# A change to a kernel

A Trainium2 kernel in raw Bass. Each change is traced through the code before it is run; then its result is given, and at the end why.

## The inputs

The reference program's inputs, by name, type and shape:

~~~text
x: float32 [16, 256, 256]
ctx_1024: float32 [16, 120, 256]
mask_BxSxS2_ik1: int32 [16, 256, 120]
L0_xattn_Wq: float32 [256, 256]
L0_xattn_Wkv: float32 [256, 512]
L0_ffn_W1: float32 [8, 256, 1024]
L0_ffn_b1: float32 [8, 1024]
L0_ffn_W2: float32 [8, 1024, 256]
L0_ffn_b2: float32 [8, 256]
L0_ffn_gate_W: float32 [256, 8]
L0_ffn_shared_W: float32 [256, 256]
L0_ffn_shared_b: float32 [256]
L0_ffn_gamma: float32 [256]
L0_ffn_beta: float32 [256]
L1_xattn_Wq: float32 [256, 256]
L1_xattn_Wk: float32 [256, 256]
L1_xattn_Wv: float32 [256, 256]
L1_ffn_weight: float32 [256, 256]
L1_ffn_bias: float32 [256]
~~~

## The kernel

This version passes the check below. Parts that the changes do not touch are left out, as marked.

~~~python
from contextlib import ExitStack
import numpy as np
import concourse.bass as bass
from concourse import mybir
from concourse.bass import IndirectOffsetOnAxis
F32 = mybir.dt.float32
BF16 = mybir.dt.bfloat16
I32 = mybir.dt.int32
U32 = mybir.dt.uint32
ALU = mybir.AluOpType
ACT = mybir.ActivationFunctionType
AX = mybir.AxisListType
P = 128
B, S, D = 16, 256, 256
TOK = B * S
# ... lines 16 to 37 left out
def ge(eng, sem, value):
    if isinstance(value, int) and value <= 0:
        return
    eng.wait_ge(sem, value)
def ge_alone(eng, sem, value, met):
    if isinstance(value, int):
        ge(eng, sem, value)
        return
    eng.lower_val(value)
    eng.wait_ge(*met)
    eng.wait_ge(sem, value)
# ... lines 49 to 51 left out
        if debug is not None and name in debug:
# ... lines 53 to 89 left out
def attention_phase(nc, sem, ident, eps_c, shared, logits, w1_sb, s_w1, x, ctx, wq0, wkv0,
                    w1, gate_w, shared_w, shared_b, x2_d, xn2_d):
    st = ExitStack()
    with st:
# ... lines 94 to 188 left out
        def batches(eng, body):
            body(0)
            body(1)
            with eng.Fori(2, B - 2) as b:
                body(b)
            body(B - 2)
            body(B - 1)
        def exists(n, limit=TILES):
            return not isinstance(n, int) or 0 <= n < limit
        with nc.Block() as block:
            @block.sync
            def _(sp):
# ... lines 201 to 229 left out
                def body(b):
                    for u in range(2):
                        t = 2 * b + u
                        if exists(t - 2):
                            store_xn2(t - 2, u)
                        if exists(b + 2, B):
                            if u == 0:
                                load_x(b + 2)
                            else:
                                load_ctx(b + 2)
                        if exists(t - 1):
                            store_x2(t - 1, 1 - u)
                            if exists(t + 1):
                                load_residual(t + 1, 1 - u)
# ... lines 244 to 247 left out
                for u in range(2):
                    sp.wait_ge(s_x2st[u], 16 * B)
                    sp.wait_ge(s_xn2st[u], 16 * B)
            @block.gpsimd
            def _(pool):
# ... lines 253 to 309 left out
                def body(b):
                    if exists(b + 1, B):
                        ln1(b + 1)
                    if exists(2 * b - 1):
                        ln2(2 * b - 1)
                    if exists(b + 1, B):
                        key_blocks(b + 1)
                    ln2(2 * b)
# ... lines 318 to 320 left out
            def _(pe):
# ... lines 322 to 334 left out
                def project(b):
                    if isinstance(b, int) and b == 0:
# ... lines 337 to 356 left out
                def scores(u, h):
                    for r in range(2):
                        rows = slice(64 * r, 64 * r + 64)
                        i = pe.matmul(S_ps[h][:, r, 0:4 * CTX], qT[rows, h, u * P:(u + 1) * P],
                                      kbd[rows, h].rearrange("p j c -> p (j c)"),
# ... lines 362 to 383 left out
                def turn_xn2(t, u):
                    pe.wait_ge(s_xn2, t + 1)
                    if isinstance(t, int) and t == TILES - 1:
# ... lines 387 to 402 left out
                def body(b):
                    for u in range(2):
                        t = 2 * b + u
                        if u == 0:
                            pe.wait_ge(s_kbd, b + 1)
                            pe.wait_ge(s_q, b + 1)
                        else:
                            pe.wait_ge(s_v, b + 1)
                        scores(u, 0)
                        if exists(t - 1):
                            turn_probs(t - 1, 2)
                            turn_probs(t - 1, 3)
                            weigh(t - 1, 2)
                            weigh(t - 1, 3)
                        scores(u, 1)
                        if u == 0:
                            values(b, t)
                        elif exists(b + 1, B):
                            transposes_in(b + 1)
                        if exists(t - 1):
                            turn_back(t - 1)
                        turn_probs(t, 0)
                        turn_probs(t, 1)
                        if u == 1 and exists(b + 1, B):
                            project(b + 1)
                        if u == 0:
                            pe.wait_ge(s_v, b + 1)
                        ge(pe, s_oT, t)
                        weigh(t, 0)
                        if exists(t - 2):
                            if isinstance(b, int) and b == 1 and u == 0:
                                pe.wait_ge(s_wsg, 32)
                            turn_xn2(t - 2, u)
                        weigh(t, 1)
                        if exists(t - 2):
                            shared_gate(t - 2)
# ... lines 439 to 450 left out
            def _(dve):
# ... lines 452 to 510 left out
                def body(b):
                    for u in range(2):
                        t = 2 * b + u
                        if u == 0 and exists(b + 1, B):
                            stats1(b + 1)
                        less_max(t, 0)
                        if exists(t - 3):
                            keep_shared(t - 3)
                        if exists(t - 2):
                            normalise2(t - 2, u)
                        less_max(t, 1)
                        if u == 0 and exists(b + 1, B):
                            normalise1(b + 1)
                        if exists(t - 1):
                            combine(t - 1, 1 - u)
# ... lines 526 to 534 left out
            def _(act):
# ... lines 536 to 565 left out
                def exponents(t, h):
                    act.wait_ge(s_sub, 2 * t + h + 1)
                    act.activation(pr[h][:], pr[h][:], ACT.Exp, scale=DH ** -0.5
                                   ).then_inc(s_exp, 1)
# ... lines 570 to 587 left out
                def body(b):
                    for u in range(2):
                        t = 2 * b + u
                        if exists(t - 1):
                            keep_probs(t - 1, 2)
                            keep_probs(t - 1, 3)
                            keep_oT(t - 1)
                        exponents(t, 0)
                        if u == 0:
                            if exists(b + 1, B):
                                guess1(b + 1)
                            keep_values(b)
                        elif exists(b + 1, B):
                            keep_inputs(b + 1)
                        keep_probs(t, 0)
                        keep_probs(t, 1)
                        if u == 1 and exists(b + 1, B):
                            keep_projected(b + 1)
                        if exists(t - 2):
                            keep_xn2T(t - 2)
                        exponents(t, 1)
                        if exists(t - 1):
                            guess2(t - 1)
# ... lines 611 to 618 left out
def routing_phase(nc, sem, w2_sb, w2, s_w2, shared, logits, weights12, gather_idx,
                  scatter_idx, tile_expert, sh_d):
    st = ExitStack()
    with st:
# ... lines 623 to 680 left out
        with nc.Block() as block:
# ... lines 682 to 701 left out
            def _(dve):
# ... lines 703 to 776 left out
                with dve.Fori(0, TILES) as t:
# ... lines 778 to 813 left out
            def _(pe):
# ... lines 815 to 826 left out
                with pe.Fori(1, TILES - 1) as t:
# ... lines 828 to 844 left out
def expert_phase(nc, sem, ident, w1_sb, w2_sb, b1_bc, b2_bc, s_w1, s_w2, s_b12, b1, b2,
                 gather_idx, scatter_idx, tile_expert, xn2_d, y_d):
    st = ExitStack()
    with st:
# ... lines 849 to 878 left out
        def tiles(eng, body):
# ... lines 880 to 882 left out
            with eng.Fori(0, (NS - 5) // 2) as g:
# ... lines 884 to 887 left out
        with nc.Block() as block:
# ... lines 889 to 895 left out
            def _(pool):
# ... lines 897 to 913 left out
                def body(n, i, first, last):
                    if not (isinstance(n, int) and n >= NS - 2):
                        gather(n + 2, i)
                    if not first:
                        scatter(n - 1, 1 - i)
                    if last:
                        scatter(n, i)
# ... lines 921 to 924 left out
            def _(pe):
# ... lines 926 to 964 left out
                def body(n, i, first, last):
                    if first:
                        pe.wait_ge(s_w2, 16)
                    if not last:
                        e = expert_of(n + 1)
                        first_product(n + 1, 0, e)
                    turn_hidden(n, 0)
                    turn_hidden(n, 1)
                    if not last:
                        first_product(n + 1, 1, e)
                        if not (isinstance(n, int) and n == NS - 2):
                            turn_rows(n + 2, i)
                    second_product(n, expert_of(n))
                tiles(pe, body)
            @block.vector
            def _(dve):
# ... lines 981 to 991 left out
                def finish(n, i, e):
                    dve.wait_ge(s_y_p, n + 1)
                    ge(dve, s_y_st[i], 8 * (n - i))
                    dve.tensor_tensor(y[i][:], y_ps[:], b2_bc[:, bass.ds(e * D, D)], ALU.add
                                      ).then_inc(s_y, 1)
# ... lines 997 to 1003 left out
                def body(n, i, first, last):
                    keep_hiddenT(n, 0)
                    keep_hiddenT(n, 1)
                    if not last:
                        e = expert_of(n + 1)
                        bias_hidden(n + 1, 0, e)
                        bias_hidden(n + 1, 1, e)
                    finish(n, i, expert_of(n))
                tiles(dve, body)
            @block.scalar
            def _(act):
# ... lines 1015 to 1026 left out
                def body(n, i, first, last):
                    if not last:
                        gelu(n + 1, 0)
                        gelu(n + 1, 1)
                        if not (isinstance(n, int) and n == NS - 2):
                            keep_rowsT(n + 2)
                tiles(act, body)
def second_phase(nc, sem, ident, eps_c, weights12, x2_d, sh_d, y_d, ctx, mask, gamma, beta,
                 wq1, wk1, wv1, ffn_w, ffn_b, out):
    st = ExitStack()
    with st:
# ... lines 1038 to 1060 left out
        x3 = [sb(f"c_x3_{i}", T2) for i in range(2)]
# ... lines 1062 to 1076 left out
        x4 = [sb(f"c_x4_{i}", T2) for i in range(2)]
        xn4 = sb("c_xn4", T2)
# ... lines 1079 to 1086 left out
        xd = sb("c_xd", T2)
# ... lines 1088 to 1091 left out
        for n, cols in (("l", 2), ("r", 4)):
            ln[n] = dict(bn=sb(f"c_{n}bn", [P, cols, 6]), mv=sb(f"c_{n}mv", [P, cols, 2]),
                         y=sb(f"c_{n}y", [P, cols]), nt=sb(f"c_{n}nt", [P, cols, 2]),
                         nb=sb(f"c_{n}nb", [P, cols]),
                         s_y=sem(f"c_{n}_guess"), s_nt=sem(f"c_{n}_newton"))
        L, R = ln["l"], ln["r"]
        s_st = {g: sem(f"c_{g}_stats") for g in ("l", "x3", "x4")}
        s_n = {g: sem(f"c_{g}_normalised") for g in ("l", "x3", "x4")}
# ... lines 1100 to 1127 left out
        s_xnT_p = sem("c_xnT_psum")
        s_xnT = sem("c_xnT_ready")
        s_ctxT_p = sem("c_ctxT_psum")
        s_ctxT = sem("c_ctxT_ready")
        s_g_p = sem("c_g_psum")
        s_g = sem("c_g_ready")
        s_v_p = sem("c_v_psum")
        s_v = sem("c_v_ready")
        s_wT_p = sem("c_weightsT_psum")
        s_wT = sem("c_weightsT_ready")
        s_kq_p = sem("c_wkq_psum")
        s_kq = sem("c_wkq_ready")
        s_keep = sem("c_mask_keep")
        s_mb = sem("c_mask_bias")
        s_z_p = sem("c_z_psum")
        s_z1 = sem("c_z_kept")
        s_z2 = sem("c_z_masked")
        s_mx = sem("c_max_ready")
        s_e = sem("c_probs_ready")
        s_pT_p = sem("c_probsT_psum")
        s_pT = sem("c_probsT_ready")
        s_o_p = sem("c_attn_psum")
        s_rs = sem("c_rs_ready")
        s_x4 = sem("c_x4_ready")
        s_mv = sem("c_norms_cleared")
        s_am = sem("c_amax_ready")
        s_sc = sem("c_scale_ready")
        s_rsc = sem("c_rscale_ready")
        s_vq = sem("c_vq_ready")
        s_ex = sem("c_exponents")
        s_mg = sem("c_magic_ready")
        s_sq = sem("c_shifted_ready")
        s_rq = sem("c_rounded_ready")
        s_xd = sem("c_xd_ready")
        s_xdT_p = sem("c_xdT_psum")
        s_xdT = sem("c_xdT_ready")
        s_f_p = sem("c_ffn_psum")
        s_x4b = sem("c_x4_bias")
        s_o = sem("c_out_ready")
# ... lines 1167 to 1178 stand in the diff
        def block_maxima(dve, src, n):
            dve.tensor_reduce(am[:], src.rearrange("p u (g c) -> p (u g) c", c=BLK), AX.X,
                              ALU.max, apply_absolute_value=True).then_inc(s_am, 1)
        def scales(dve, n):
            dve.wait_ge(s_am, n + 1)
            ge(dve, s_xd, n)
            dve.tensor_scalar(sc[:], am[:], 1.0 / QMAX, TINY, ALU.mult, ALU.max
                              ).then_inc(s_sc, 1)
        def reciprocal_scales(dve, n):
            dve.wait_ge(s_sc, n + 1)
            dve.reciprocal(rsc[:], sc[:]).then_inc(s_rsc, 1)
        def blocks(a):
            return a[:].rearrange("p u (g c) -> p (u g) c", c=BLK)
        def per_block(a):
            return a[:].unsqueeze(2).broadcast_to([P, 2 * NB, BLK])
        def to_blocks(pool, src, n):
            pool.wait_ge(s_rsc, n + 1)
            ge(pool, s_sq, n)
            pool.tensor_tensor(blocks(vq), src, per_block(rsc), ALU.mult).then_inc(s_vq, 1)
        def exponents(dve, n):
            dve.wait_ge(s_vq, n + 1)
            dve.tensor_scalar(ex[:].bitcast(U32), vq[:].bitcast(U32), 0x7F800000, None,
                              ALU.bitwise_and).then_inc(s_ex, 1)
        def magic(dve, n):
            dve.wait_ge(s_ex, n + 1)
            dve.tensor_scalar(mg[:], ex[:], 1.0, ROUND3, ALU.max, ALU.mult).then_inc(s_mg, 1)
        def shift(dve, n):
            dve.wait_ge(s_mg, n + 1)
            dve.scalar_tensor_tensor(out=sq[:], in0=vq[:], scalar=TIE, in1=mg[:], op0=ALU.add,
                                     op1=ALU.add).then_inc(s_sq, 1)
        def shift_back(dve, n):
            dve.wait_ge(s_sq, n + 1)
            dve.tensor_tensor(rq[:], sq[:], mg[:], ALU.subtract).then_inc(s_rq, 1)
        def scale_back(dve, dst, n):
            dve.wait_ge(s_rq, n + 1)
            ge(dve, s_xdT_p, n)
            dve.tensor_tensor(blocks(dst), blocks(rq), per_block(sc), ALU.mult).then_inc(s_xd, 1)
        def stats(dve, g, col, of, src):
            for u in range(2):
                i = dve.bn_stats(g["bn"][:, col + u, :], src[:, u, :])
            i.then_inc(s_st[of], 1)
        def mean_var(dve, g, col, of, n):
            ge_alone(dve, s_st[of], 2 * n + 1, (s_vec, 48))
            for u in range(2):
                i = dve.bn_aggr(g["mv"][:, col + u, :], g["bn"][:, col + u, :])
            i.then_inc(s_st[of], 1)
# ... lines 1225 to 1229 left out
        def newton(pool, g, n):
# ... lines 1231 to 1234 left out
            pool.tensor_scalar(c, g["mv"][:, :, 1], EPS, -0.5, ALU.add, ALU.mult
                               ).then_inc(g["s_nt"], 1)
            pool.wait_ge(g["s_nt"], 5 * n + 1)
            pool.tensor_tensor(a, a, c, ALU.mult).then_inc(g["s_nt"], 1)
            ge_alone(pool, g["s_nt"], 5 * n + 2, (s_vec, 48))
            pool.tensor_scalar(a, a, 1.5, None, ALU.add).then_inc(g["s_nt"], 1)
            pool.wait_ge(g["s_nt"], 5 * n + 3)
            pool.tensor_tensor(a, a, g["y"][:], ALU.mult).then_inc(g["s_nt"], 1)
            pool.wait_ge(g["s_nt"], 5 * n + 4)
            pool.tensor_tensor(g["nb"][:], a, g["nb"][:], ALU.mult).then_inc(g["s_nt"], 1)
        def normalise(act, g, col, of, dst, src, n):
            act.wait_ge(g["s_nt"], 5 * n + 5)
            for u in range(2):
                i = act.activation(dst[:, u, :], src[:, u, :], ACT.Identity,
                                   bias=g["nb"][:, col + u:col + u + 1],
                                   scale=g["nt"][:, col + u, 0:1])
            i.then_inc(s_n[of], 1)
        with nc.Block() as block:
            @block.sync
            def _(sp):
                def rows(a, b):
                    return a[bass.ds(b * S, S), :].rearrange("(u p) d -> p u d", p=P)
                def load(n, i):
                    ge(sp, s_a2, n - 1)
                    sp.dma_start(yk[i][:].rearrange("p u k d -> p u (k d)"),
                                 y_d.rearrange("(t k) d -> t (k d)", k=2)[bass.ds(n * S, S), :]
                                 .rearrange("(u p) d -> p u d", p=P)).then_inc(s_yk[i], 16)
                    ge(sp, s_acc, n - 1)
                    sp.dma_start(sh[i][:], rows(sh_d, n)).then_inc(s_sh[i], 16)
                    ge(sp, s_x3, n - 1)
                    sp.dma_start(x2[i][:], rows(x2_d, n)).then_inc(s_x2[i], 16)
                def load_attention(n, i):
                    ge(sp, s_ctxT_p, n - 1)
                    sp.dma_start(ctx_t[i][0:CTX, :], ctx[bass.ds(n, 1)]
                                 .rearrange("o p d -> (o p) d")).then_inc(s_ctx[i], 16)
                    ge(sp, s_keep, n - 1)
                    sp.dma_start(mk[i][:], mask[bass.ds(n, 1)]
                                 .rearrange("o (u p) c -> p (o u) c", p=P)).then_inc(s_mk[i], 16)
                load(0, 0)
                sp.dma_start(fw[:], ffn_w.rearrange("(u p) d -> p u d", p=P)).then_inc(s_fw, 16)
                for dst, src in ((gam, gamma), (bet, beta), (fb, ffn_b)):
                    sp.dma_start(dst[:], src.partition_broadcast(P)).then_inc(s_vec, 16)
                load_attention(0, 0)
                for dst, src in ((wk, wk1), (wq, wq1), (wv, wv1)):
                    sp.dma_start(dst[:], src.rearrange("(k p) n -> p k n", p=P)).then_inc(s_w, 16)
                def body(n, i):
# ... lines 1281 to 1289 stand in the diff
            def _(pool):
                def keep_weights(n, i):
                    ge(pool, s_a2, n - 1)
                    pool.tensor_copy(w12[i][:], weights12[:, bass.ds(2 * n, 2), :]
                                     ).then_inc(s_w12, 1)
                def add_beta(n, i):
                    pool.wait_ge(s_x2[i], 8 * (n - i) + 16)
                    if isinstance(n, int) and n == 0:
                        pool.wait_ge(s_vec, 48)
                    pool.tensor_tensor(x2[i][:], x2[i][:],
                                       bet[:].unsqueeze(1).broadcast_to(T2), ALU.add
                                       ).then_inc(s_x2b, 1)
                def times_gamma(n):
                    pool.wait_ge(s_n["l"], n + 1)
                    pool.tensor_tensor(nrm[:], nrm[:], gam[:].unsqueeze(1).broadcast_to(T2),
                                       ALU.mult).then_inc(s_gm, 1)
                def mask_bias(n):
                    ge_alone(pool, s_keep, n + 1, (s_vec, 48))
                    pool.tensor_scalar(bias[:], keep[:], -MASKED, MASKED, ALU.mult, ALU.add
                                       ).then_inc(s_mb, 1)
                def add_bias(n, i):
                    pool.wait_ge(s_x4, n + 1)
                    ge(pool, s_o, n - 1)
                    pool.tensor_tensor(x4b[i][:], x4[i][:], fb[:].unsqueeze(1).broadcast_to(T2),
                                       ALU.add).then_inc(s_x4b, 1)
                pool.memset(R["mv"][:], 1.0).then_inc(s_mv, 1)
                keep_weights(0, 0)
                to_blocks(pool, blocks(fw), 0)
                add_beta(0, 0)
                def body(n, i):
                    if exists(n + 1):
                        keep_weights(n + 1, 1 - i)
                    if exists(n - 1):
                        mask_bias(n - 1)
                    if exists(n):
# ... lines 1325 to 1338 stand in the diff
            def _(dve):
                def add_second(n, i):
                    dve.wait_ge(s_a1, n + 1)
                    for u in range(2):
                        a = dve.scalar_tensor_tensor(out=acc[:, u, :], in0=yk[i][:, u, 1, :],
                                                     scalar=w12[i][:, u, 1:2], in1=acc[:, u, :],
                                                     op0=ALU.mult, op1=ALU.add)
                    a.then_inc(s_a2, 1)
                def add_shared(n, i):
                    dve.wait_ge(s_a2, n + 1)
                    dve.wait_ge(s_sh[i], 8 * (n - i) + 16)
                    dve.scalar_tensor_tensor(out=acc[:], in0=sh[i][:], scalar=0.5, in1=acc[:],
                                             op0=ALU.mult, op1=ALU.add).then_inc(s_acc, 1)
                def residual(n, i):
                    dve.wait_ge(s_gm, n + 1)
                    dve.wait_ge(s_x2b, n + 1)
                    ge(dve, s_n["x3"], n - 1)
                    dve.tensor_tensor(x3[i][:], nrm[:], x2[i][:], ALU.add).then_inc(s_x3, 1)
                def mark(n, i):
                    dve.wait_ge(s_mk[i], 8 * (n - i) + 16)
                    ge(dve, s_mb, n)
                    dve.tensor_scalar(keep[:], mk[i][:], 0.0, None, ALU.not_equal
                                      ).then_inc(s_keep, 1)
                def scaled(n):
                    dve.wait_ge(s_z_p, n + 1)
                    ge(dve, s_e, n)
                    dve.scalar_tensor_tensor(out=z[:], in0=z_ps, scalar=float(D) ** -0.5,
                                             in1=keep[:], op0=ALU.mult, op1=ALU.mult
                                             ).then_inc(s_z1, 1)
                def masked(n):
                    dve.wait_ge(s_z1, n + 1)
                    dve.wait_ge(s_mb, n + 1)
                    dve.tensor_tensor(z[:], z[:], bias[:], ALU.add).then_inc(s_z2, 1)
                def row_maxima(n):
                    dve.wait_ge(s_z2, n + 1)
                    dve.tensor_reduce(nmax[:], z[:], AX.X, ALU.max, negate=True).then_inc(s_mx, 1)
                def probs_sums(n):
                    dve.wait_ge(s_e, n + 1)
                    dve.reciprocal(rs[:], psum_[:]).then_inc(s_rs, 1)
                def attended(n, i):
                    dve.wait_ge(s_rs, n + 1)
                    dve.wait_ge(s_o_p, n + 1)
                    ge(dve, s_x4b, n - 1)
                    for u in range(2):
                        a = dve.scalar_tensor_tensor(out=x4[i][:, u, :], in0=o_ps[:, u, :],
                                                     scalar=rs[:, u:u + 1], in1=x3[i][:, u, :],
                                                     op0=ALU.mult, op1=ALU.add)
                    a.then_inc(s_x4, 1)
                def finish(n, i):
                    dve.wait_ge(s_f_p, n + 1)
                    dve.wait_ge(s_x4b, n + 1)
                    ge(dve, s_ost, 16 * n)
                    dve.tensor_tensor(o[:], x4b[i][:], f_ps[:], ALU.add).then_inc(s_o, 1)
                dve.wait_ge(s_fw, 16)
                block_maxima(dve, fw[:], 0)
                scales(dve, 0)
                reciprocal_scales(dve, 0)
                exponents(dve, 0)
                magic(dve, 0)
                shift(dve, 0)
                shift_back(dve, 0)
                scale_back(dve, fwd, 0)
                dve.wait_ge(s_vec, 48)
                dve.wait_ge(s_mv, 1)
# ... lines 1403 to 1425 stand in the diff
                    if exists(n):
# ... lines 1427 to 1452 stand in the diff
                def scale_first(n, i):
                    act.wait_ge(s_w12, n + 1)
                    act.wait_ge(s_yk[i], 8 * (n - i) + 16)
                    ge(act, s_n["l"], n)
                    for u in range(2):
                        a = act.mul(acc[:, u, :], yk[i][:, u, 0, :], w12[i][:, u, 0:1])
                    a.then_inc(s_a1, 1)
                def keep_xnT(n):
                    act.wait_ge(s_xnT_p, n + 1)
                    ge(act, s_z_p, n)
                    act.copy(xnT[:], xnT_ps[:]).then_inc(s_xnT, 1)
                def keep_context(n):
                    act.wait_ge(s_ctxT_p, n + 1)
                    ge(act, s_v_p, n)
                    act.copy(ctxT[:], ctxT_ps).then_inc(s_ctxT, 1)
                def keep_projected(n, i):
                    act.wait_ge(s_g_p, n + 1)
                    ge(act, s_z_p, n - 1)
                    act.copy(gT[i][:], g_ps[:]).then_inc(s_g, 1)
                    act.wait_ge(s_v_p, n + 1)
                    ge(act, s_o_p, n - 1)
                    act.copy(vv[i][0:CTX, :], v_ps).then_inc(s_v, 1)
                def exps(n):
                    act.wait_ge(s_mx, n + 1)
                    ge(act, s_pT_p, n)
                    ge(act, s_rs, n)
                    for u in range(2):
                        a = act.activation(pr[:, u, :], z[:, u, :], ACT.Exp, bias=nmax[:, u:u + 1],
                                           accum_out=psum_[:, u:u + 1])
                    a.then_inc(s_e, 1)
                def keep_probsT(n):
                    act.wait_ge(s_pT_p, n + 1)
                    ge(act, s_o_p, n)
                    act.copy(pT[0:CTX], pT_ps).then_inc(s_pT, 1)
                def keep_xdT(n):
                    act.wait_ge(s_xdT_p, n + 2)
                    ge(act, s_f_p, n)
                    act.copy(xdT[:], xdT_ps[:]).then_inc(s_xdT, 1)
                load_exp_and_log(nc, act)
                act.wait_ge(s_wT_p, 1)
                act.copy(wkT[:], xnT_ps[:]).then_inc(s_wT, 1)
                act.wait_ge(s_wT_p, 2)
                act.copy(wqT[:], w_ps[:]).then_inc(s_wT, 1)
                act.wait_ge(s_kq_p, 1)
                act.copy(wkq[:], o_ps[:]).then_inc(s_kq, 1)
                scale_first(0, 0)
                keep_context(0)
                act.wait_ge(s_xdT_p, 1)
                act.copy(wdT[:].rearrange("p k (u n) -> p u k n", u=2), xdT_ps[:]
                         ).then_inc(s_wdT, 1)
                def body(n, i):
# ... lines 1504 to 1517 stand in the diff
                        normalise(act, L, 0, "l", nrm, acc, n)
# ... lines 1519 to 1534 stand in the diff
            def _(pe):
                def turn_quantised(src, n):
                    pe.wait_ge(s_xd, n + 1)
                    if isinstance(n, int) and n == 1:
                        pe.wait_ge(s_wdT, 1)
                    elif not isinstance(n, int) or n > 1:
                        pe.wait_ge(s_xdT, n - 1)
                    for u in range(2):
                        for k in range(KC):
                            j = pe.transpose(xdT_ps[:, u, k, :], src[:, u, k * P:(k + 1) * P],
                                             ident[:])
                    j.then_inc(s_xdT_p, 1)
                def linear(n):
                    pe.wait_ge(s_xdT, n + 1)
                    ge(pe, s_o, n)
                    for u in range(2):
                        for k in range(KC):
                            j = pe.matmul(f_ps[:, u, :], xdT[:, u, k, :], wdT[:, k, :],
                                          start=(k == 0), stop=(k == KC - 1))
                    j.then_inc(s_f_p, 1)
                def turn_weights(dst, src):
                    for m in range(KC):
                        for k in range(KC):
                            j = pe.transpose(dst[:, m, k * P:(k + 1) * P],
                                             src[:, k, m * P:(m + 1) * P], ident[:])
                    j.then_inc(s_wT_p, 1)
                def weights_product():
                    pe.wait_ge(s_wT, 2)
                    for k in range(KC):
                        for m in range(KC):
                            j = pe.matmul(o_ps[:, k, :], wkT[:, m, k * P:(k + 1) * P],
                                          wqT[:, m, :], start=(m == 0), stop=(m == KC - 1))
                    j.then_inc(s_kq_p, 1)
                def turn_context(n, i):
                    pe.wait_ge(s_ctx[i], 8 * (n - i) + 16)
                    ge(pe, s_ctxT, n)
                    for k in range(KC):
                        j = pe.transpose(ctxT_ps[:, k, :], ctx_t[i][0:CTX, k * P:(k + 1) * P],
                                         ident[0:CTX, 0:CTX])
                    j.then_inc(s_ctxT_p, 1)
                def turn_rows(n):
                    pe.wait_ge(s_n["x3"], n + 1)
# ... lines 1577 to 1582 left out
                def project(n):
                    if isinstance(n, int) and n == 0:
# ... lines 1585 to 1589 left out
                            j = pe.matmul(g_ps[:, m, :], wkq[:, k, m * P:(m + 1) * P],
                                          ctxT[:, k, :], start=(k == 0), stop=(k == KC - 1))
                    j.then_inc(s_g_p, 1)
                    ge(pe, s_v, n)
                    for k in range(KC):
                        j = pe.matmul(v_ps, ctxT[:, k, :], wv[:, k, :],
                                      start=(k == 0), stop=(k == KC - 1))
                    j.then_inc(s_v_p, 1)
                def scores(n, i):
                    pe.wait_ge(s_g, n + 1)
                    pe.wait_ge(s_xnT, n + 1)
                    ge(pe, s_z1, n)
                    for u in range(2):
                        for k in range(KC):
                            j = pe.matmul(z_ps[:, u, :], xnT[:, k, u * P:(u + 1) * P], gT[i][:, k, :],
                                          start=(k == 0), stop=(k == KC - 1))
                    j.then_inc(s_z_p, 1)
                def turn_probs(n):
                    pe.wait_ge(s_e, n + 1)
                    ge(pe, s_pT, n)
                    for u in range(2):
                        j = pe.transpose(pT_ps[:, u, :], pr[:, u, :], ident[:])
                    j.then_inc(s_pT_p, 1)
                def weigh(n, i):
                    pe.wait_ge(s_pT, n + 1)
                    pe.wait_ge(s_v, n + 1)
                    ge(pe, s_x4, n)
                    for u in range(2):
                        j = pe.matmul(o_ps[:, u, :], pT[0:CTX, u, :], vv[i][0:CTX, :],
                                      start=True, stop=True)
                    j.then_inc(s_o_p, 1)
                pe.wait_ge(s_w, 48)
                turn_weights(xnT_ps, wk)
                turn_weights(w_ps, wq)
                weights_product()
                turn_quantised(fwd, 0)
                turn_context(0, 0)
                def body(n, i):
                    if exists(n):
                        project(n)
# ... lines 1630 to 1645 stand in the diff
        "L0_ffn_shared_b", "L0_ffn_gamma", "L0_ffn_beta", "L1_xattn_Wq", "L1_xattn_Wk",
        "L1_xattn_Wv", "L1_ffn_weight", "L1_ffn_bias"]
def kernel(**inputs):
    import concourse.bacc as bacc
    from concourse.bass_utils import run_bass_kernel_spmd
    nc = bacc.Bacc("TRN2", target_bir_lowering=False, num_devices=1)
    arrays, args = {}, []
    for name in _INS:
        a = np.ascontiguousarray(inputs[name])
        arrays[f"in_{name}"] = a
        args.append(nc.dram_tensor(f"in_{name}", a.shape, mybir.dt.from_np(a.dtype),
                                   kind="ExternalInput").ap())
    result = nc.dram_tensor("result", (TOK, D), F32, kind="ExternalOutput").ap()
    build(nc, *args, result)
    r = run_bass_kernel_spmd(nc, [arrays], core_ids=[0])
    return r.results[0]["result"].reshape(B, S, D)
~~~

## The check

Each version is built for the chip and then run in the instruction-level simulator with its race detector on. The run must end, and the outputs must be finite and agree with the reference within bounds. A version can fail by a data race, a semaphore race, a deadlock, NaN or inf, wrong values, a read of memory that it has not written, or a refusal by the build. The simulator fills memory that was never written with NaN and refuses most reads of bytes that still belong to an earlier tile.

## Change 1, to the kernel above

~~~diff
--- before.py
+++ after.py
@@ -1167,12 +1167,12 @@
         s_ost = sem("c_out_stored")
         s_wdT = sem("c_wdT_ready")
         def batches(eng, body):
-            for n in range(5):
+            for n in range(6):
                 body(n, n % 2)
-            with eng.Fori(0, (B - 6) // 2) as g:
-                body(2 * g + 5, 1)
+            with eng.Fori(0, (B - 8) // 2) as g:
                 body(2 * g + 6, 0)
-            for n in range(B - 1, B + 4):
+                body(2 * g + 7, 1)
+            for n in range(B - 2, B + 5):
                 body(n, n % 2)
         def exists(n):
             return not isinstance(n, int) or 0 <= n < B
@@ -1281,9 +1281,9 @@
                     if exists(n + 1):
                         load(n + 1, 1 - i)
                         load_attention(n + 1, 1 - i)
-                    if exists(n - 4):
-                        sp.wait_ge(s_o, n - 3)
-                        sp.dma_start(rows(out, n - 4), o[:]).then_inc(s_ost, 16)
+                    if exists(n - 5):
+                        sp.wait_ge(s_o, n - 4)
+                        sp.dma_start(rows(out, n - 5), o[:]).then_inc(s_ost, 16)
                 batches(sp, body)
                 sp.wait_ge(s_ost, 16 * B)
             @block.gpsimd
@@ -1325,14 +1325,14 @@
                         ge(pool, s_n["l"], n)
                         newton(pool, L, n)
                         times_gamma(n)
-                    if exists(n - 2):
-                        to_blocks(pool, blocks(xn4), n - 1)
-                        add_bias(n - 2, i)
+                    if exists(n - 3):
+                        to_blocks(pool, blocks(xn4), n - 2)
+                        add_bias(n - 3, 1 - i)
                     if exists(n + 1):
                         add_beta(n + 1, 1 - i)
-                    if exists(n) or exists(n - 1):
+                    if exists(n) or exists(n - 2):
                         ge(pool, s_n["x3"], n)
-                        ge(pool, s_n["x4"], n - 1)
+                        ge(pool, s_n["x4"], n - 2)
                         newton(pool, R, n)
                 batches(pool, body)
             @block.vector
@@ -1403,23 +1403,34 @@
                 def body(n, i):
                     if exists(n):
                         add_second(n, i)
-                    if exists(n - 4):
-                        finish(n - 4, i)
+                    if exists(n - 2):
+                        probs_sums(n - 2)
+                    if exists(n - 5):
+                        finish(n - 5, 1 - i)
                     if exists(n):
                         add_shared(n, i)
-                    if exists(n - 3):
-                        exponents(dve, n - 2)
+                    if exists(n - 4):
+                        exponents(dve, n - 3)
                     if exists(n):
                         dve.wait_ge(s_acc, n + 1)
                         stats(dve, L, 0, "l", acc)
-                    if exists(n - 3):
-                        magic(dve, n - 2)
+                    if exists(n - 4):
+                        magic(dve, n - 3)
                     if exists(n):
                         mean_var(dve, L, 0, "l", n)
-                    if exists(n - 3):
-                        shift(dve, n - 2)
-                        shift_back(dve, n - 2)
-                        scale_back(dve, xd, n - 2)
+                    if exists(n - 4):
+                        shift(dve, n - 3)
+                    if exists(n - 2):
+                        attended(n - 2, i)
+                    if exists(n - 4):
+                        shift_back(dve, n - 3)
+                    if exists(n - 2):
+                        dve.wait_ge(s_x4, n - 1)
+                        stats(dve, R, 2, "x4", x4[i])
+                    if exists(n - 4):
+                        scale_back(dve, xd, n - 3)
+                    if exists(n - 2):
+                        mean_var(dve, R, 2, "x4", n - 2)
                     if exists(n - 1):
                         scaled(n - 1)
                         masked(n - 1)
@@ -1427,26 +1438,16 @@
                         mark(n, i)
                     if exists(n - 1):
                         row_maxima(n - 1)
-                    if exists(n - 2):
-                        dve.wait_ge(s_n["x4"], n - 1)
-                        block_maxima(dve, xn4[:], n - 1)
-                        scales(dve, n - 1)
-                        reciprocal_scales(dve, n - 1)
+                    if exists(n - 3):
+                        dve.wait_ge(s_n["x4"], n - 2)
+                        block_maxima(dve, xn4[:], n - 2)
+                        scales(dve, n - 2)
+                        reciprocal_scales(dve, n - 2)
                     if exists(n):
                         residual(n, i)
-                    if exists(n - 1):
-                        probs_sums(n - 1)
-                    if exists(n):
                         dve.wait_ge(s_x3, n + 1)
                         stats(dve, R, 0, "x3", x3[i])
-                    if exists(n - 1):
-                        attended(n - 1, 1 - i)
-                    if exists(n):
                         mean_var(dve, R, 0, "x3", n)
-                    if exists(n - 1):
-                        dve.wait_ge(s_x4, n)
-                        stats(dve, R, 2, "x4", x4[1 - i])
-                        mean_var(dve, R, 2, "x4", n - 1)
                 batches(dve, body)
             @block.scalar
             def _(act):
@@ -1504,14 +1505,13 @@
                     if exists(n - 1):
                         ge(act, s_xnT_p, n - 1)
                         normalise(act, R, 0, "x3", xn3, x3[1 - i], n - 1)
+                        keep_xnT(n - 1)
                     if exists(n):
                         act.wait_ge(s_st["l"], 2 * n + 2)
                         guess(act, L, n)
-                    if exists(n - 1):
-                        keep_xnT(n - 1)
-                    if exists(n - 2):
-                        ge(act, s_vq, n - 1)
-                        normalise(act, R, 2, "x4", xn4, x4[i], n - 1)
+                    if exists(n - 3):
+                        ge(act, s_vq, n - 2)
+                        normalise(act, R, 2, "x4", xn4, x4[1 - i], n - 1)
                     if exists(n):
                         keep_projected(n, i)
                         ge(act, s_x3, n)
@@ -1519,16 +1519,16 @@
                     if exists(n - 1):
                         exps(n - 1)
                         keep_probsT(n - 1)
-                    if exists(n - 3):
-                        keep_xdT(n - 3)
+                    if exists(n - 4):
+                        keep_xdT(n - 4)
                     if exists(n + 1):
                         scale_first(n + 1, 1 - i)
                         keep_context(n + 1)
                     if exists(n):
                         act.wait_ge(s_st["x3"], 2 * n + 2)
-                    if exists(n - 1):
-                        act.wait_ge(s_st["x4"], 2 * n)
-                    if exists(n) or exists(n - 1):
+                    if exists(n - 2):
+                        act.wait_ge(s_st["x4"], 2 * n - 2)
+                    if exists(n) or exists(n - 2):
                         guess(act, R, n)
                 batches(act, body)
             @block.tensor
@@ -1630,16 +1630,16 @@
                     if exists(n - 1):
                         turn_rows(n - 1)
                         scores(n - 1, 1 - i)
-                    if exists(n - 3):
-                        turn_quantised(xd, n - 2)
+                    if exists(n - 4):
+                        turn_quantised(xd, n - 3)
                     if exists(n - 1):
                         turn_probs(n - 1)
                     if exists(n + 1):
                         turn_context(n + 1, 1 - i)
                     if exists(n - 1):
                         weigh(n - 1, 1 - i)
-                    if exists(n - 3):
-                        linear(n - 3)
+                    if exists(n - 4):
+                        linear(n - 4)
                 batches(pe, body)
 _INS = ["x", "ctx_1024", "mask_BxSxS2_ik1", "L0_xattn_Wq", "L0_xattn_Wkv", "L0_ffn_W1",
         "L0_ffn_b1", "L0_ffn_W2", "L0_ffn_b2", "L0_ffn_gate_W", "L0_ffn_shared_W",
~~~

### Trace

**Step 1. The hunks in order.**
- `batches`: the prologue is trips 0..5, the loop bodies are `2g+6` and `2g+7` for g = 0..3, and the tail is trips 14..20 (B = 16). It was 0..4, the loop, then 15..19.
- sync: the store of `o` moves from batch n-4 to n-5 (`s_o`, `s_ost`).
- gpsimd: `to_blocks`/`add_bias` go to batch n-3 with slot 1-i. The guard on `newton(pool, R, n)` becomes `exists(n) or exists(n - 2)`, and its `s_n["x4"]` wait becomes n-2.
- vector, first hunk: `probs_sums(n-2)`, `finish(n-5)`, quantise steps at index n-3, and `attended(n-2)`, x4 `stats` and x4 `mean_var` early in the body.
- vector, second hunk: block maxima and scales at index n-2; the old late x4 block is removed.
- scalar, first hunk: `keep_xnT` moves up; the x4 `normalise` is for batch n-3, slot 1-i.
- scalar, second hunk: `keep_xdT(n-4)`; the `s_st["x4"]` wait becomes 2n-2; `guess(R)` is guarded by n or n-2.
- tensor: `turn_quantised(xd, n-3)` and `linear(n-4)`.

**Step 2. Loop cover.** The loop bodies run 6,7 / 8,9 / 10,11 / 12,13, with parities 0 and 1 as passed. With 0..5 and 14..20, each trip runs once. The last store is batch 15 at trip 20, so `s_ost` reaches 16·16. Inside the loop every `exists` is true, and n-5 ≥ 1.

**Step 3. Slots of x4, x4b and x3.** At trip 6, `attended(4, 0)` overwrites `x4[0]` of batch 2. `ge(dve, s_x4b, n - 1)` is 3, which covers `add_bias(2)`. The x4 normalise of batch 2 runs on scalar at trip 5, and vector waited at trip 5 for `s_n["x4"]` ≥ 3. `add_bias(3, 1)` reuses `x4b[1]` of batch 1, and its `ge(pool, s_o, n - 1)` is 2, which `finish(1)` at vector trip 6 raises. `attended(4, 0)` reads `x3[0]` before `residual(6, 0)` rewrites it later in the same vector stream, with vector's wait for `s_x4` ≥ 5, which `attended(4, 0)` raises, between the two. The slots close.

**Step 4. Quantise chain.** At trip 6 vector runs `exponents` through `scale_back` at index 3, whose `to_blocks` was at gpsimd trip 5. It then runs `scales(4)`, which needs `s_xd` ≥ 4, and indices 0..3 give 4. `to_blocks(4)` needs `s_rsc` ≥ 5 and `s_sq` ≥ 4, both from vector trip 6. Tensor turns index 3 (`s_xdT_p` = 4). `keep_xdT(2)` waits for 4, and `linear(2)` waits for `s_xdT` ≥ 3. `finish(2)` comes at trip 7. These counts agree.

**Step 5. Probabilities and attention.** Does `exps(n-1)` block against the later `probs_sums`? At trip 2, `exps(1)` needs `s_rs` ≥ 1, raised by `probs_sums(0)` near the start of vector trip 2, which needs only `exps(0)` of scalar trip 1. `weigh(1)` at tensor trip 2 needs `s_x4` ≥ 1, from `attended(0)` in vector trip 2. That in turn needs `weigh(0)` of tensor trip 1. No cycle forms.

**Step 6. Statistics shared through `R["mv"]`.** `newton(R, n)` reads `g["mv"][:, :, 1]`, all four columns. Vector writes columns 2 and 3 in `mean_var(dve, R, 2, "x4", n - 2)`. What holds that write until the previous `newton` has read?

The old block stood behind `attended(n-1)`. Its `s_o_p` ≥ n led through `weigh(n-1)`, `s_pT` and `exps(n-1)` to scalar trip n. There `normalise(act, R, 0, "x3", ...)` had already waited for `s_nt` ≥ 5n, the end of `newton(R, n-1)`. The removed position carried that order.

**Step 7. The new position, trip 2.** The write is `mean_var(R, 2, "x4", 0)`; the earlier read is `newton(R, 1)` at the end of gpsimd trip 1. Vector's waits in trip 2 up to the write are these:
- `s_a1` ≥ 3: `scale_first(2)`, scalar trip 1, issued before `guess(act, R, 1)`. Its `s_w12` ≥ 3 comes from `keep_weights(2)`, at the start of gpsimd trip 1.
- `s_e` ≥ 1: `exps(0)`, scalar trip 1, earlier still.
- `s_a2`, `s_acc`, `s_st`: vector's own increments. `s_sh[0]` ≥ 24: a load gated by `s_acc` ≥ 1.
- `s_o_p` ≥ 1: `weigh(0)`, tensor trip 1. It leads to `keep_probsT(0)`, before `guess(R, 1)`; the other tensor waits of that trip reach no later scalar work.
- `s_rs`, `s_x4`: vector's own. `ge(dve, s_x4b, -1)` waits for nothing, and finish and quantise do not exist yet.

None descends from `newton(R, 1)`. Its last `mv` read precedes `s_nt` increments that only scalar trip 2 consumes, and no vector wait before the write depends on scalar trip 2.

**Step 8. Does a later trip close it?** At trip 6 the added waits are `s_f_p` ≥ 2 (`linear(1)`, tensor trip 5), `s_vq` ≥ 4 (`to_blocks(3)`, gpsimd trip 5, before `newton(R, 5)`) and `s_x4b` ≥ 3 (the same trip, also before `newton`). All precede the read. `s_z_p`, `s_n["x4"]` and `s_gm` would order it, but they are waited on after the write. The engines are unsynchronised except through semaphores, as the Trainium skill's architecture overview states, so gpsimd's read and vector's write of columns 2 and 3 are unordered. The body of `guess` is left out and is not needed here.

**Step 9. Tail counts of the same group.** `newton(R)` now runs for n = 0..17. At n = 17, `exists(15)` is true, and `ge(pool, s_n["x3"], n)` waits for 17. The x3 `normalise` runs only for `exists(n - 1)`, n = 1..16, giving 16 increments. The wait is never met. Scalar trip 18 then waits for `s_nt` ≥ 90 with 85 reached. The old guard stopped at 16 and needed 16. This is a certain hang near the end.

**Step 10. Other waits.** Scalar's `s_st["x4"]` ≥ 2n-2 at n = 17 is 32, and 16 batches give 32. `newton`'s `s_n["x4"]` ≥ 15 at n = 17 is met by batches 0..14. The moved `keep_xnT` keeps its own two waits.

**Step 11. Weighing.** There are two faults. The unordered write of `R["mv"]` is present from trip 2 on any timing, because no semaphore path exists. The unmeetable wait for `s_n["x3"]` ≥ 17 is reached only at trip 17. A race detector that follows semaphore order should report the `mv` pair first. If it judged only by observed timing, the hang would be the result. The forecast is a data race.

Verdict before the run: it fails with a data race (chance of passing: 2 in 100).

### Result

The version failed with a data race.

~~~text
RaceCondition: Single-core race (core 0)
WRITE(c_rmv) without proper synchronization with prior op READ(c_rmv) which is Pool instruction #617, but this WRITE is only synchronized with Pool instructions through #613.
Prior Instruction I-4147 :  PL TensorScalarPtr out=[dt.float32@c_rnt_set+1:[[8, 128], [2, 4]]] in=[dt.float32@c_rmv_set+1:[[8, 128], [2, 4]], 0.00001, -0.5] op0=AluOpType.add reverse0=False op1=AluOpType.mult reverse1=False apply_transpose=False is_tensor_scalar_addr=False is_scalar_tensor_tensor=False is_tensor_tensor_scan=False negate_second_output=False  update:S[c_r_newton]++1
Current Instruction I-4694 : DVE BNStatsAggregate wait:S[c_x4_stats]>=1 out=[dt.float32@c_rmv_set+4:[[8, 128], [1, 2]]] in=[dt.float32@c_rbn_set+12:[[24, 128], [1, 6]]] 
~~~

## Trying a fix

Steps 6 and 7 hold: DVE's write to `c_rmv` under `c_x4_stats` >= 1 is `mean_var` of x4 batch 0, ordered only through Pool #613, not `newton`'s read #617. Vector needs a wait on `R["s_nt"]`. Step 9's wait for `s_n["x3"]` >= 17 must go too.

~~~diff
--- before.py
+++ after.py
@@ -1332,5 +1332,6 @@
                         add_beta(n + 1, 1 - i)
                     if exists(n) or exists(n - 2):
-                        ge(pool, s_n["x3"], n)
+                        if exists(n - 1):
+                            ge(pool, s_n["x3"], n)
                         ge(pool, s_n["x4"], n - 2)
                         newton(pool, R, n)
@@ -1426,4 +1427,5 @@
                         shift_back(dve, n - 3)
                     if exists(n - 2):
+                        dve.wait_ge(R["s_nt"], 5 * n)
                         dve.wait_ge(s_x4, n - 1)
                         stats(dve, R, 2, "x4", x4[i])
~~~

`R["s_nt"]` >= 5n means `newton(R, n - 1)` has ended, and nothing it needs comes from vector trip n, so no cycle forms. At trip 17 the count is 85, which `newton` 0 to 16 supply. There `s_n["x4"]` >= 15 still orders `newton(R, 17)` after all x3 normalises, as scalar runs in order. The left-out body of `guess` and the register-valued wait in the loop are the remaining risks, and both look small. Chance of passing: 88 in 100.

The patched version passed the check.

The pass confirms that the wait orders the x4 write after `newton(R, n - 1)` and that the tail ends; it was not run on a chip. This cures both faults and keeps the staggering. `5 * n` waits for all five increments, though the first, 5n-4, already follows the read of `mv`, so the overlap with the last four steps is given up. Neither hunk was tested alone, and the argument against a cycle rests partly on left-out lines.

## Why change 1 failed

Engines are ordered only through semaphores, as the Trainium skill's architecture overview states, so a shared scratch like `R["mv"]` needs a path from its last reader to its next writer. Before the change such paths were by-products of standing late in vector's body, behind the waits of `scaled(n - 1)` and `attended(n - 1)` and, where batch n exists, of `residual(n, i)`.

A chip is exposed too. In trip 2 the overwritten columns hold only the memset 1.0. From trip 3 a late Pool read could take batch t-2's variance for batch t-3; that is not run.

The trace in hindsight. The forecast was right, and steps 6 and 7 decided it, down to the trip and the pair.

Step 7, "`s_sh[0]` ≥ 24": `add_shared(2, 0)` waits for 8·2+16 = 32. Step 7, `s_nt` increments "that only scalar trip 2 consumes": Pool waits on them too, in `pool.wait_ge(g["s_nt"], 5 * n + 1)`. Step 8's list of added waits at trip 6 misses `s_ost` ≥ 16 in `finish(1, 1)` and `s_xdT_p` ≥ 3 in `scale_back(dve, xd, 3)`; they lead to the store of batch 0 in sync trip 5 and to `turn_quantised(xd, 2)` in tensor trip 5. None of these changes the finding.

Step 7's claim about the other tensor waits rests partly on left-out lines of `turn_rows` and `project`; the message settles it.

Step 9's hang recounts correctly, but the failing run does not show it. The patched version skips that wait at trip 17 through `if exists(n - 1):` and ends.

To carry over. When a block moves to an earlier place or a batch later in a software pipeline, trace each wait it stood behind to the other engines' reads of shared scratch such as `R["mv"]`. Recount waits at the tail when a guard gains a trip.
